# A change to a kernel

A Trainium2 kernel in Tile for eight cores. Each change is traced through the code before it is run; then its result is given, and at the end why.

## The reference

~~~python
import numpy as np
import jax
import jax.numpy as jnp
def _softmax(x, axis=-1):
    return jax.nn.softmax(x, axis=axis)
def _gelu(x):
    return jax.nn.gelu(x, approximate=True)
def _silu(x):
    return jax.nn.silu(x)
def _sigmoid(x):
    return jax.nn.sigmoid(x)
def _layernorm(x, axis=-1, eps=1e-05):
    m = jnp.mean(x, axis=axis, keepdims=True)
    v = jnp.var(x, axis=axis, keepdims=True)
    return (x - m) / jnp.sqrt(v + eps)
def _scatter_add(tgt, idx, src, axis=0):
    return tgt.at[idx].add(src)
def _segment_sum(src, seg, n):
    return jax.ops.segment_sum(src, seg, n)
kernel_name = 'mk_audio_tower_d1_tok_audfeat1024_r4_bc4ad7'
def setup_float32(seed: int=0):
    np.random.seed(seed)
    _w = jnp.asarray
    def _rec_inputs():
        import jax
        import jax.numpy as jnp
        _rk = jax.random.key(0)
        x = 0.00021031 + 1.00007 * jax.random.normal(jax.random.fold_in(_rk, 1), (16, 750, 256), jnp.float32)
        return x
    x = _rec_inputs()
    def _L0_tok_setup():
        import jax, jax.numpy as jnp
        import numpy as np
        DB4_DEC_LO = np.array([-0.010597401784997278, 0.032883011666982945, 0.030841381835986965, -0.18703481171888114, -0.02798376941698385, 0.6308807679295904, 0.7148465705525415, 0.23037781330885523], dtype=np.float64)
        NUM_LEVELS = 2
        def _afb1d_low(y, h0):
            B, D, N = y.shape
            L = h0.shape[0]
            outsize = (N + L - 1) // 2
            p = 2 * (outsize - 1) - N + L
            yp = jnp.pad(y, ((0, 0), (0, 0), (p // 2, p - p // 2)))
            k = jnp.broadcast_to(h0[None, None, :], (D, 1, L))
            return jax.lax.conv_general_dilated(yp, k, window_strides=(2,), padding='VALID', dimension_numbers=('NCH', 'OIH', 'NCH'), feature_group_count=D)
        key = jax.random.key(0)
        x = jax.random.normal(key, (8, 1024, 256), dtype=jnp.float32)
        h0 = jnp.asarray(DB4_DEC_LO[::-1].copy(), dtype=jnp.float32)
        return {'x': x, 'h0': h0}
    _L0_tok_all = _L0_tok_setup()
    _L0_tok_in = {k: v for k, v in _L0_tok_all.items() if k in ('h0',)}
    del _L0_tok_all
    def _L0_attn_setup():
        import jax, jax.numpy as jnp
        import numpy as np
        NUM_HEADS = 32
        EPS = 1e-15
        key = jax.random.key(0)
        k1, k2, k3, k4 = jax.random.split(key, 4)
        B, N, C = (8, 1024, 256)
        x = jax.random.normal(k1, (B, N, C), dtype=jnp.float32)
        qkv_weight = jax.random.normal(k2, (3 * C, C), dtype=jnp.float32) * C ** (-0.5)
        proj_weight = jax.random.normal(k3, (C, C), dtype=jnp.float32) * C ** (-0.5)
        proj_bias = jax.random.normal(k4, (C,), dtype=jnp.float32) * 0.01
        return {'x': x, 'qkv_weight': qkv_weight, 'proj_weight': proj_weight, 'proj_bias': proj_bias}
    _L0_attn_all = _L0_attn_setup()
    _L0_attn_in = {k: v for k, v in _L0_attn_all.items() if k in ('qkv_weight', 'proj_weight', 'proj_bias')}
    del _L0_attn_all
    def _L0_ffn_setup():
        import jax, jax.numpy as jnp
        import numpy as np
        B, S, H, E = (2, 2048, 256, 8)
        SCALE = 0.5
        key = jax.random.key(0)
        k1, k2 = jax.random.split(key)
        x = jax.random.normal(k1, (B, S, H), dtype=jnp.float32)
        gate_w = jax.random.normal(k2, (E, H), dtype=jnp.float32) * 0.02
        coeff = SCALE * (1.0 + 0.05 * jnp.arange(E, dtype=jnp.float32))
        expert_w = coeff[:, None, None] * jnp.eye(H, dtype=jnp.float32)
        return {'x': x, 'gate_w': gate_w, 'expert_w': expert_w}
    _L0_ffn_all = _L0_ffn_setup()
    _L0_ffn_in = {k: v for k, v in _L0_ffn_all.items() if k in ('gate_w', 'expert_w')}
    del _L0_ffn_all
    return {'x': x, 'L0_tok_h0': _L0_tok_in['h0'], 'L0_attn_qkv_weight': _L0_attn_in['qkv_weight'], 'L0_attn_proj_weight': _L0_attn_in['proj_weight'], 'L0_attn_proj_bias': _L0_attn_in['proj_bias'], 'L0_ffn_gate_w': _L0_ffn_in['gate_w'], 'L0_ffn_expert_w': _L0_ffn_in['expert_w']}
def reference_float32(x, L0_tok_h0, L0_attn_qkv_weight, L0_attn_proj_weight, L0_attn_proj_bias, L0_ffn_gate_w, L0_ffn_expert_w):
    import jax
    import jax.numpy as jnp
    def _L0_tok_ref(x, h0):
        import jax, jax.numpy as jnp
        import numpy as np
        DB4_DEC_LO = np.array([-0.010597401784997278, 0.032883011666982945, 0.030841381835986965, -0.18703481171888114, -0.02798376941698385, 0.6308807679295904, 0.7148465705525415, 0.23037781330885523], dtype=np.float64)
        NUM_LEVELS = 2
        def _afb1d_low(y, h0):
            B, D, N = y.shape
            L = h0.shape[0]
            outsize = (N + L - 1) // 2
            p = 2 * (outsize - 1) - N + L
            yp = jnp.pad(y, ((0, 0), (0, 0), (p // 2, p - p // 2)))
            k = jnp.broadcast_to(h0[None, None, :], (D, 1, L))
            return jax.lax.conv_general_dilated(yp, k, window_strides=(2,), padding='VALID', dimension_numbers=('NCH', 'OIH', 'NCH'), feature_group_count=D)
        y = jnp.swapaxes(x, 1, 2)
        for _ in range(NUM_LEVELS):
            y = _afb1d_low(y, h0)
        return jnp.swapaxes(y, 1, 2)
    def _L0_attn_ref(x, qkv_weight, proj_weight, proj_bias):
        import jax, jax.numpy as jnp
        import numpy as np
        NUM_HEADS = 32
        EPS = 1e-15
        B, N, C = x.shape
        H = NUM_HEADS
        D = C // H
        qkv = jax.nn.relu(jnp.einsum('bnc,oc->bno', x, qkv_weight))
        qkv = qkv.reshape(B, N, 3, H, D)
        q, k, v = (qkv[:, :, 0], qkv[:, :, 1], qkv[:, :, 2])
        v_pad = jnp.concatenate([v, jnp.ones((B, N, H, 1), dtype=v.dtype)], axis=-1)
        vk = jnp.einsum('bnhe,bnhd->bhed', v_pad.astype(jnp.float32), k.astype(jnp.float32))
        vk_q = jnp.einsum('bhed,bnhd->bnhe', vk, q.astype(jnp.float32))
        proj_input = (vk_q[..., :D] / (vk_q[..., D:] + EPS)).astype(qkv.dtype)
        proj_input = proj_input.reshape(B, N, C)
        y = jnp.einsum('bnc,oc->bno', proj_input, proj_weight) + proj_bias
        return y
    def _L0_ffn_ref(x, gate_w, expert_w):
        import jax, jax.numpy as jnp
        import numpy as np
        B, S, H, E = (2, 2048, 256, 8)
        SCALE = 0.5
        scores = jnp.einsum('bsh,eh->bse', x, gate_w)
        chosen = jnp.argmax(scores, axis=-1)
        onehot = jax.nn.one_hot(chosen, gate_w.shape[0], dtype=x.dtype)
        expert_out = jnp.einsum('bsh,efh->bsef', x, expert_w)
        return x + jnp.einsum('bsef,bse->bsf', expert_out, onehot)
    h = _L0_tok_ref(x, L0_tok_h0)
    h = h + _L0_attn_ref(_layernorm(h, axis=-1), L0_attn_qkv_weight, L0_attn_proj_weight, L0_attn_proj_bias)
    h = h + _L0_ffn_ref(_layernorm(h, axis=-1), L0_ffn_gate_w, L0_ffn_expert_w)
    return h
_drawn_inputs = setup_float32
def setup_float32(seed=0):
    import zlib
    import numpy as np
    out = dict(_drawn_inputs(seed))
    spreads = {}
    factors = {'L0_attn_proj_bias': 6.347, 'L0_ffn_gate_w': 2.9}
    for name, (base, spread) in spreads.items():
        noise = np.random.default_rng([zlib.crc32(name.encode()), seed]).standard_normal(out[name].shape)
        drawn = base * np.exp(spread * noise) if base else spread * noise
        out[name] = jnp.asarray(drawn.astype(out[name].dtype))
    for name, factor in factors.items():
        out[name] = (out[name] * factor).astype(out[name].dtype)
    return out
def setup_inputs():
    return {k: jnp.asarray(v).astype(jnp.bfloat16) for k, v in setup_float32(0).items()}
def reference(**inputs):
    out = reference_float32(**{k: v.astype(jnp.float32) for k, v in inputs.items()})
    return jax.tree.map(lambda v: v.astype(jnp.bfloat16), out)
~~~

## The kernel

This version passes the check below.

~~~python
import concourse.bass as bass
from concourse import mybir
from concourse.libnrt import (
    PhysicalAddress,
    get_dma_mask_from_physical,
    logical_to_physical_core_id,
)
BF = mybir.dt.bfloat16
F32 = mybir.dt.float32
U32 = mybir.dt.uint32
ACTF = mybir.ActivationFunctionType
ALU = mybir.AluOpType
GROUPS = [list(range(8))]
EPS_LN = 1e-5
EPS_ATT = 1e-15
NB = 2
TN = 384
ORDER = """
bd1:V bd2:V bd3:V bd4:V bd5:V ws:A wta:P wtb:P wT:A g1:G bd6:V conv0:P io:A hT0:A hsq0:V conv1:P
hT1:A q0:P stA:P qq0:V q1:P hsq1:A msA:A vrA:V gs:V stB:P qq1:A msB:A kv0:P lnA:A vrB:V wes0:V kk0:A
wes1:V kv1:P rrA:A gt:P gT:V weta:P lnB:A kk1:A rrB:A vo0:V vo1:V kv2:P r1A:A wetb:P r1B:A esB:V
ks0:P esA:V kk2:A weT:A vk0:P ks1:P dm0:V dm1:V vo2:A de0:P wpt:P ld0:A vm0:V de1:P vk1:P wpT:V gp:P
vm1:V nu0:P spA:P rd0:A at0:V bi0:P ld1:A gP:V rd1:A nu1:P at1:V spB:P bi1:P scA:P pr0:P mxA:V miA:V
scB:P pr1:P h10:A ohA:V gmA:A h11:A mk0a:P mxB:V miB:V mk0b:P re0:P gmB:A xm0a:V hq0:A xm0b:V rn0:A
mk01:P re1:P g2:G ex0a:P ixB:V ib2:P hq1:A xm01:V ib1:P mq20:V ex0b:P s2:P mq21:V rn1:A ex01:P
xm20:V ex20:P g3:V gl:A xm21:V ex21:P mq10:V gr:A o0:V xm10:V re2:P mq11:V xm11:V ex10:P rn2:A o2:V
ex11:P o1:V
""".split()
def input_shard_spec():
    every = ("core_a", "core_b", "hbm")
    return {
        "x": (every, None, None),
        "L0_attn_qkv_weight": (every, None),
        "L0_ffn_expert_w": (every, None, None),
    }
def windows(ap, n, step, width):
    return bass.AP(ap.tensor, ap.offset, [list(ap.ap[0]), [step, n], [1, width]])
def bc(ap, dim, n):
    shape = list(ap.shape)
    assert shape[dim] == 1, shape
    shape[dim] = n
    return ap.broadcast_to(shape)
def kernel(tc, ins, outs):
    nc = tc.nc
    x = ins["x"]
    out = outs[0]
    V, A, P, T, S = nc.vector, nc.scalar, nc.gpsimd, nc.tensor, nc.sync
    with (
        tc.sbuf_pool(name="const", bufs=1) as cp,
        tc.psum_pool(name="psh", bufs=2) as psh,
        tc.psum_pool(name="psr", bufs=5) as psr,
        tc.psum_pool(name="psw", bufs=1) as psw,
    ):
        def ps(shape, dt=F32):
            return psr.tile(shape, dt, tag="ps", name="ps")
        def sb(name, shape, dt=BF):
            return cp.tile(shape, dt, name=name)
        wall = sb("wall", [128, 2, 768])
        weall = sb("weall", [128, 8, 512])
        oall = sb("oall", [128, 3, 8, 256])
        o = sb("o", [128, 3, 256])
        with (
            tc.collective(replica_groups=GROUPS, shared_outs=[wall[:], weall[:], oall[:]], sems=5) as cc,
        ):
            with tc.manual_schedule(engines={mybir.EngineType.PE, mybir.EngineType.Activation, mybir.EngineType.DVE, mybir.EngineType.SP}):
                body(tc, nc, ins, cc, sb, ps, psh, psw, wall, weall, o)
            dst = out[:, :, :].rearrange("b i f -> (b i) f").rearrange("(r k p) f -> p k r f", k=3, p=128)
            for arm in tc.SwitchCoreId([mybir.EngineType.Pool, mybir.EngineType.SP]):
                rank = arm.logical % 8
                node = arm.node_id_4
                def phys(r):
                    return logical_to_physical_core_id(arm.logical - rank + r, node, trn_type="TRN2")
                sems = cc.sems[2:5]
                if rank:
                    pa = PhysicalAddress.from_phys(phys(0), node_id=node)
                    mask = get_dma_mask_from_physical(phys(rank), phys(0))
                    for k in TILES:
                        cc.remote_dma(oall[:, k, rank, :], o[:, k, :], remote_sem=sems[k], pid=pa.pnc, routing_id=pa.rid, dma_engine_mask=mask)
                else:
                    total = sum(bin(get_dma_mask_from_physical(phys(r), phys(0))).count("1") for r in range(1, 8))
                    for k in TILES:
                        cc.wait_inc(sems[k], total, acquire=[oall[:, k, :, :]])
                        S.dma_start(out=dst[:, k, 0, :], in_=o[:, k, :])
                        S.dma_start(out=dst[:, k, 1:8, :], in_=oall[:, k, 1:8, :])
FILL = dict(s.split(":") for s in """
wtb:3 conv0:13 conv1:2 q0:4 vk0:1 nu1:2 scB:1
""".split())
TILES = sorted(range(3), key=lambda k: [s.startswith(f"o{k}:") for s in ORDER].index(True))
def body(tc, nc, ins, cc, sb, ps, psh, psw, wall, weall, o):
    x = ins["x"]
    V, A, P, T, S = nc.vector, nc.scalar, nc.gpsimd, nc.tensor, nc.sync
    def copy(e, dst, src):
        (A.copy if e == "A" else V.tensor_copy)(dst, src)
    A.preload_act_table_set("natural_log_exp_and_others")
    ones = sb("ones", [128, 192])
    V.memset(ones[:], 1.0)
    w_nat = sb("w_nat", [96, 256])
    S.dma_start(out=w_nat[:], in_=ins["L0_attn_qkv_weight"][:, :])
    h0p = sb("h0p", [128, 16])
    V.memset(h0p[:, 0:4], 0.0)
    V.memset(h0p[:, 12:16], 0.0)
    S.dma_start(out=h0p[:, 4:12], in_=bc(ins["L0_tok_h0"][:].unsqueeze(0), 0, 128))
    xs = [sb(f"x{b}", [128, 5, 256]) for b in range(NB)]
    xl = sb("xl", [110, NB, 256])
    S.dma_start(out=xs[0][:], in_=x[0, 0:640, :].rearrange("(c p) d -> p c d", p=128))
    S.dma_start(out=xl[:], in_=x[:, 640:750, :].rearrange("b p d -> p b d"))
    S.dma_start(out=xs[1][:], in_=x[1, 0:640, :].rearrange("(c p) d -> p c d", p=128))
    we_nat = sb("we_nat", [128, 2, 256])
    wp_nat = sb("wp_nat", [128, 2, 256])
    g_nat = sb("g_nat", [128, 256])
    V.memset(g_nat[:], 0.0)
    bias = sb("bias", [128, 256])
    V.memset(bias[:], 0.0)
    def late_loads():
        V.memset(wp_nat[:, 0, 0:2], 0.0)
        S.dma_start(out=wp_nat[:], in_=ins["L0_attn_proj_weight"][:, :].rearrange("(t p) c -> p t c", p=128))
        S.dma_start(out=we_nat[:], in_=ins["L0_ffn_expert_w"][0, :, :].rearrange("(t p) c -> p t c", p=128))
        S.dma_start(out=g_nat[0:8, :], in_=ins["L0_ffn_gate_w"][:, :])
        S.dma_start(out=bias[0:1, :], in_=ins["L0_attn_proj_bias"][:].unsqueeze(0))
    ident = sb("ident", [128, 128])
    P.affine_select(out=ident[:], in_=ones[:, 0:128], pattern=[[-1, 128]], compare_op=ALU.is_equal, fill=0.0, base=0, channel_multiplier=1)
    ident_eps = sb("ident_eps", [128, 128])
    P.tensor_scalar(ident_eps[:], ident[:], EPS_ATT, None, ALU.mult)
    bm0, bmask = sb("bm0", [128, 128]), sb("bmask", [128, 128])
    P.affine_select(out=bm0[:], in_=ones[:, 0:128], pattern=[[-8, 16], [0, 8]], compare_op=ALU.is_ge, fill=0.0, base=0, channel_multiplier=1)
    P.affine_select(out=bmask[:], in_=bm0[:], pattern=[[8, 16], [0, 8]], compare_op=ALU.is_ge, fill=0.0, base=7, channel_multiplier=-1)
    iota8 = sb("iota8", [128, 1, 8], U32)
    P.iota(iota8[:, 0, :], [[1, 8]], base=0, channel_multiplier=0)
    oc = sb("oc", [128, 1])
    V.memset(oc[:], 1.0 / 256)
    eps = sb("eps", [128, 1], F32)
    V.memset(eps[:], EPS_LN)
    gT = sb("gT", [128, 2, 10])
    V.memset(gT[:, :, 0:1], 1.0 / 256)
    phase = sb("phase", [128, 4])
    with nc.allow_low_precision(reason="a sum of zeros and a one"):
        V.tensor_reduce(phase[:], ident[:].rearrange("p (a r) -> p r a", r=4), mybir.AxisListType.X, ALU.add)
        quarter = sb("quarter", [128, 42])
        V.memset(quarter[:], 0.0)
        V.tensor_reduce(quarter[:, 5:37], ident[:].rearrange("p (a r) -> p a r", r=4), mybir.AxisListType.X, ALU.add)
    warm_ps = psw.tile([128, 512], F32, name="warm_ps")
    def warm(n, cols=512):
        for _ in range(n):
            T.matmul(warm_ps[:, 0:cols], ones[:, 0:128], ones[:, 0:1].broadcast_to([128, cols]), start=True, stop=True)
    warm(3)
    steps = {}
    def step(f):
        steps[f.__name__] = f
        return f
    def each(*tags):
        def deco(f):
            for t in tags:
                steps[f"{f.__name__}{t}"] = lambda e, t=t: f(e, t)
            return f
        return deco
    R = {}
    R["band"] = sb("band", [128, 37])
    @step
    def bd1(e):
        R["hr"] = sb("hr", [128, 5, 4], F32)
        V.tensor_tensor(R["hr"][:], windows(h0p[:, 2:14], 5, 2, 4), bc(phase[:].unsqueeze(1), 1, 5), ALU.mult)
    @step
    def bd2(e):
        R["ev"] = sb("ev", [128, 5], F32)
        V.tensor_reduce(R["ev"][:], R["hr"][:], mybir.AxisListType.X, ALU.add)
    @step
    def bd3(e):
        R["pt"] = sb("pt", [128, 6, 5], F32)
        V.tensor_tensor(R["pt"][:], windows(h0p[:], 6, 2, 5), bc(R["ev"][:, ::-1].unsqueeze(1), 1, 6), ALU.mult)
    @step
    def bd4(e):
        R["taps"] = sb("taps", [128, 6])
        with nc.allow_low_precision(reason="the filter in the inputs' type"):
            V.tensor_reduce(R["taps"][:], R["pt"][:], mybir.AxisListType.X, ALU.add)
    @step
    def bd5(e):
        R["pb"] = sb("pb", [128, 37, 6])
        V.tensor_tensor(R["pb"][:], windows(quarter[:], 37, 1, 6), bc(R["taps"][:].unsqueeze(1), 1, 37), ALU.mult)
    @step
    def bd6(e):
        with nc.allow_low_precision(reason="at most one term is not zero"):
            V.tensor_reduce(R["band"][:], R["pb"][:], mybir.AxisListType.X, ALU.add)
        late_loads()
    def row_sum(e, out, src, acc, bias=0.0):
        with nc.allow_low_precision(reason="means, an operand of the PE"):
            if e == "A":
                A.activation(out, src, ACTF.Copy, scale=-1.0 / 256, bias=bias, accum_out=acc)
            else:
                V.tensor_scalar(out, src, -1.0 / 256, 256 * bias, ALU.mult, ALU.add, accum_out=acc)
    nmw = sb("nmw", [96, 1])
    junk = sb("junk", [128, 4, 256])
    @step
    def ws(e):
        row_sum(e, junk[0:96, 0, :], w_nat[:], nmw[:])
    @step
    def wta(e):
        R["wt"] = ps([128, 2, 96])
        for c in range(2):
            T.matmul(R["wt"][:, c, :], w_nat[:, c * 128:(c + 1) * 128], ident[0:96, 0:96], start=(c == 0), stop=False, skip_group_check=True)
    @step
    def wtb(e):
        for c in range(2):
            T.matmul(R["wt"][:, c, :], bc(nmw[:], 1, 128), ident[0:96, 0:96], start=False, stop=(c == 1), skip_group_check=True)
    @step
    def wT(e):
        R["wT"] = sb("wT", [128, 2, 96])
        copy(e, R["wT"][:], R["wt"][:])
    @step
    def g1(e):
        d = wall[:].rearrange("p c (r j) -> p c r j", r=8)
        inc = cc.remote_dma_broadcast_einops(d, R["wT"][:], remote_sem=cc.sems[0], repeat="R p c j -> S p c R j")
        cc.wait_inc(cc.sems[0], inc, acquire=[wall[:]])
    @step
    def wpt(e):
        R["wpt"] = ps([128, 2, 256], BF)
        for c in range(2):
            for t in range(2):
                T.transpose(R["wpt"][:, c, t * 128:(t + 1) * 128], wp_nat[:, t, c * 128:(c + 1) * 128], ident[:])
    @step
    def wpT(e):
        R["wpT"] = sb("wpT", [128, 2, 256])
        copy(e, R["wpT"][:], R["wpt"][:])
    nme = sb("nme", [128, 2])
    @each(0, 1)
    def wes(e, t):
        row_sum(e, junk[:, 1 + t, :], we_nat[:, t, :], nme[:, t:t + 1], -1.0 / 65536)
    @step
    def weta(e):
        R["wet"] = ps([128, 2, 256])
        for c in range(2):
            for t in range(2):
                p = R["wet"][:, c, t * 128:(t + 1) * 128]
                T.matmul(p, we_nat[:, t, c * 128:(c + 1) * 128], ident[:], start=(c == 0 and t == 0), stop=False, skip_group_check=True)
                if c == t:
                    T.matmul(p, ident[:], ident[:], start=False, stop=False, skip_group_check=True)
    @step
    def wetb(e):
        for c in range(2):
            for t in range(2):
                T.matmul(R["wet"][:, c, t * 128:(t + 1) * 128], bc(nme[:, t:t + 1], 1, 128), ident[:], start=False, stop=(c == 1 and t == 1), skip_group_check=True)
    @step
    def weT(e):
        R["weT"] = sb("weT", [128, 512])
        copy(e, R["weT"][:], R["wet"][:].rearrange("p c f -> p (c f)"))
    @step
    def g2(e):
        inc = cc.remote_dma_broadcast_einops(weall[:], R["weT"][:], remote_sem=cc.sems[1], repeat="R p f -> S p R f")
        cc.wait_inc(cc.sems[1], inc, acquire=[weall[:]])
    gn = sb("gn", [128, 1])
    @step
    def gs(e):
        row_sum(e, junk[:, 3, :], g_nat[:], gn[:])
    @step
    def gt(e):
        R["gt"] = p = ps([128, 2, 9])
        for c in range(2):
            cs = slice(c * 128, (c + 1) * 128)
            T.matmul(p[:, c, 0:8], g_nat[:, cs], ident[:, 0:8], start=(c == 0), stop=False, skip_group_check=True)
            T.matmul(p[:, c, 0:8], bc(gn[:], 1, 128), ident[:, 0:8], start=False, stop=False, skip_group_check=True)
            T.matmul(p[:, c, 8:9], bias[:, cs], ident[:, 0:1], start=False, stop=(c == 1), skip_group_check=True)
    steps["gT"] = lambda e: copy(e, gT[:, :, 1:10], R["gt"][:])
    @step
    def gp(e):
        R["gp"] = p = ps([128, 2, 9])
        for c in range(2):
            for f in range(2):
                T.matmul(p[:, c, :], wp_nat[:, f, c * 128:(c + 1) * 128], gT[:, f, 0:9], start=(c == 0 and f == 0), stop=(c == 1 and f == 1), skip_group_check=True)
    @step
    def gP(e):
        R["gP"] = sb("gP", [128, 2, 9])
        copy(e, R["gP"][:], R["gp"][:])
    h1 = sb("h1", [128, 2, TN])
    h1sq = sb("h1sq", [128, 2, TN])
    def new(name, b, shape, dt=BF):
        R[f"{name}{b}"] = sb(f"{name}_{b}", shape, dt)
        return R[f"{name}{b}"]
    @each(0, 1)
    def conv(e, b):
        R[f"hps{b}"] = hps = psh.tile([128, 2, 192], F32, name="hps")
        for c in range(6):
            src, K = (xs[b][:, c, :], 128) if c < 5 else (xl[:, b, :], 110)
            w = min(37, 192 - 32 * c)
            for g in range(2):
                T.matmul(hps[:, g, 32 * c:32 * c + w], src[:, g * 128:(g + 1) * 128], R["band"][0:K, 0:w], start=(c == 0 and g == 0), stop=False, skip_group_check=True)
    hT_ = sb("hT", [128, 2, TN])
    hsq_ = sb("hsq", [128, 2, TN])
    def cols(b):
        return slice(b * 192, (b + 1) * 192)
    @each(0, 1)
    def hT(e, b):
        copy(e, hT_[:, :, cols(b)], R[f"hps{b}"][:])
    @each(0, 1)
    def hsq(e, b):
        d = hsq_[:, :, cols(b)]
        if e == "A":
            A.activation(d, R[f"hps{b}"][:], ACTF.Square)
        else:
            V.tensor_tensor(d, hT_[:, :, cols(b)], hT_[:, :, cols(b)], ALU.mult)
    SPAN = {"A": (0, 1), "B": (1, 3)}
    rr_, r1_, es_ = sb("rr", [128, 3], F32), sb("r1", [128, 4]), sb("es", [128, 4])
    def tok(k):
        return slice(k * 128, (k + 1) * 128)
    def moments(p, k0, k1, a, a2):
        for k in range(k0, k1):
            for j, src in enumerate((a, a2)):
                for c in range(2):
                    T.matmul(p[:, j, k - k0:k - k0 + 1], src[:, c, tok(k)], oc[:], start=(c == 0), stop=(c == 1))
    @each("A", "B")
    def st(e, s):
        k0, k1 = SPAN[s]
        R[f"st{s}"] = p = ps([128, 2, k1 - k0])
        moments(p, k0, k1, hT_, hsq_)
    @each("A", "B")
    def ms(e, s):
        n = SPAN[s][1] - SPAN[s][0]
        A.activation(new("ms", s, [128, n], F32)[:], R[f"st{s}"][:, 0, :], ACTF.Square)
    @each("A", "B")
    def vr(e, s):
        n = SPAN[s][1] - SPAN[s][0]
        d = new("vr", s, [128, n], F32)
        if n == 1:
            V.tensor_scalar(d[:], R["stA"][:, 1, :], R["msA"][:], R["msA"][:], ALU.max, ALU.subtract)
        else:
            V.scalar_tensor_tensor(d[:], R[f"ms{s}"][:], -1.0, R[f"st{s}"][:, 1, :], ALU.mult, ALU.add)
            V.tensor_scalar(d[:], d[:], 0.0, None, ALU.max)
    @each("A", "B")
    def ln(e, s):
        n = SPAN[s][1] - SPAN[s][0]
        A.activation(new("ln", s, [128, n], F32)[:], R[f"vr{s}"][:], ACTF.Ln, bias=eps[:])
    @each("A", "B")
    def rr(e, s):
        A.activation(rr_[:, slice(*SPAN[s])], R[f"ln{s}"][:], ACTF.Exp, scale=-1.0)
    @each("A", "B")
    def r1(e, s):
        if s == "A":
            A.activation(r1_[:, 0:1], R["lnA"][:], ACTF.Exp, scale=-0.5)
        else:
            A.activation(r1_[0:64, 1:4:2], R["lnB"][0:64, :], ACTF.Exp, scale=-0.5)
            A.activation(r1_[64:128, 2:4], R["lnB"][64:128, :], ACTF.Exp, scale=-0.5)
    @each("A", "B")
    def es(e, s):
        if s == "A":
            V.scalar_tensor_tensor(es_[:, 0:1], R["vrA"][:], EPS_LN, r1_[:, 0:1], ALU.add, ALU.mult)
        else:
            V.scalar_tensor_tensor(es_[:, 1:3], bc(R["vrB"][:, 0:1], 1, 2), EPS_LN, r1_[:, 1:3], ALU.add, ALU.mult)
            V.scalar_tensor_tensor(es_[:, 3:4], R["vrB"][:, 1:2], EPS_LN, r1_[:, 3:4], ALU.add, ALU.mult)
    V.memset(r1_[:], 0.0)
    SEGS = [[(0, slice(0, 128), slice(0, 128)), (1, slice(0, 64), slice(128, 192))], [(1, slice(64, 128), slice(0, 64)), (2, slice(0, 128), slice(64, 192))]]
    kk_, vv_ = sb("kk", [128, 3, 256]), sb("vv", [128, 3, 256])
    @each(0, 1, 2)
    def kv(e, t):
        R[f"kv{t}"] = p = ps([128, 512])
        for c in range(2):
            T.matmul(p[:], hT_[:, c, tok(t)], wall[:, c, 256:768], start=(c == 0), stop=(c == 1))
    def relu(e, d, s):
        if e == "A":
            A.activation(d, s, ACTF.Relu)
        else:
            V.tensor_scalar(d, s, 0.0, None, ALU.max)
    for b in range(NB):
        new("lden", b, [128, 2, 192], F32)
        new("rden", b, [128, 2, 192], F32)
    @each(0, 1, 2)
    def kk(e, t):
        relu(e, kk_[:, t, :], R[f"kv{t}"][:, 0:256])
    @each(0, 1, 2)
    def vo(e, t):
        d, s, r = vv_[:, t, :], R[f"kv{t}"][:, 256:512], rr_[:, t:t + 1]
        if e == "A":
            A.activation(d, s, ACTF.Relu, scale=r)
        else:
            V.tensor_scalar(d, s, r, 0.0, ALU.mult, ALU.max)
    @each(0, 1)
    def q(e, b):
        R[f"q{b}"] = p = ps([128, 2, 192])
        for g in range(2):
            for c in range(2):
                T.matmul(p[:, g, :], wall[:, c, g * 128:(g + 1) * 128], hT_[:, c, cols(b)], start=(c == 0), stop=(c == 1))
    @each(0, 1)
    def qq(e, b):
        relu(e, new("qq", b, [128, 2, 192])[:], R[f"q{b}"][:])
    @each(0, 1)
    def ks(e, b):
        R[f"ks{b}"] = p = ps([128, 2, 1])
        for g in range(2):
            for i, (t, rows, _) in enumerate(SEGS[b]):
                T.matmul(p[:, g, :], kk_[:, t, g * 128:(g + 1) * 128], r1_[:, t + b:t + b + 1], start=(i == 0), stop=(i == 1))
    @each(0, 1)
    def dm(e, b):
        V.tensor_tensor(new("dm", b, [128, 2, 128])[:], bc(bmask[:].unsqueeze(1), 1, 2), bc(R[f"ks{b}"][:], 2, 128), ALU.mult)
    @each(0, 1)
    def vk(e, b):
        R[f"vk{b}"] = p = ps([128, 2, 128])
        first = R.setdefault("vk_first", b) == b
        segs = sorted(SEGS[b], key=lambda s: (s[0] == 1) == first)
        for i, (t, rows, _) in enumerate(segs):
            for g in range(2):
                T.matmul(p[:, g, :], kk_[rows, t, g * 128:(g + 1) * 128], vv_[rows, t, g * 128:(g + 1) * 128], start=(i == 0 and g == 0), stop=(i == 1), skip_group_check=True)
    @each(0, 1)
    def vm(e, b):
        V.tensor_tensor(new("vm", b, [128, 2, 128])[:], R[f"vk{b}"][:], bc(bmask[:].unsqueeze(1), 1, 2), ALU.mult)
    @each(0, 1)
    def de(e, b):
        R[f"de{b}"] = p = ps([128, 2, 192])
        for g in range(2):
            for i, (t, rows, to) in enumerate(SEGS[b]):
                T.matmul(p[:, g, to], bc(es_[:, t + b:t + b + 1], 1, 128), ident_eps[:, rows], start=(g == 0 and i == 0), stop=False, skip_group_check=True)
        for g in range(2):
            T.matmul(p[:, g, :], R[f"dm{b}"][:, g, :], R[f"qq{b}"][:, g, :], start=False, stop=(g == 1), skip_group_check=True)
    @each(0, 1)
    def ld(e, b):
        A.activation(R[f"lden{b}"][:], R[f"de{b}"][:], ACTF.Ln)
    @each(0, 1)
    def rd(e, b):
        A.activation(R[f"rden{b}"][:], R[f"lden{b}"][:], ACTF.Exp, scale=-1.0)
    @each(0, 1)
    def nu(e, b):
        R[f"nu{b}"] = p = ps([128, 2, 192])
        for g in range(2):
            T.matmul(p[:, g, :], R[f"vm{b}"][:, g, :], R[f"qq{b}"][:, g, :], start=True, stop=True)
    at_ = sb("at", [128, 2, TN])
    @each(0, 1)
    def at(e, b):
        V.tensor_tensor(at_[:, :, cols(b)], R[f"nu{b}"][:], R[f"rden{b}"][:], ALU.mult)
    @each(0, 1)
    def bi(e, b):
        for g in range(2):
            T.matmul(R[f"hps{b}"][:, g, :], bias[:, g * 128:(g + 1) * 128], ones[:, 0:192], start=False, stop=False, skip_group_check=True)
    @each(0, 1)
    def pr(e, b):
        for f in range(2):
            for c in range(2):
                T.matmul(R[f"hps{b}"][:, f, :], R["wpT"][:, c, f * 128:(f + 1) * 128], at_[:, c, cols(b)], start=False, stop=(f == 1 and c == 1), skip_group_check=True)
    def h1_out(e, b):
        copy(e, h1[:, :, cols(b)], R[f"hps{b}"][:])
    for b in range(NB):
        steps[f"h1{b}"] = lambda e, b=b: h1_out(e, b)
    @each(0, 1)
    def hq(e, b):
        if e == "A":
            A.activation(h1sq[:, :, cols(b)], R[f"hps{b}"][:], ACTF.Square)
        else:
            (P if e == "Q" else V).tensor_tensor(h1sq[:, :, cols(b)], h1[:, :, cols(b)], h1[:, :, cols(b)], ALU.mult)
    oh = sb("oh", [128, 1, 8])
    r2 = sb("r2", [128, 3], F32)
    @each("A", "B")
    def sp(e, s):
        k0, k1 = SPAN[s]
        R[f"sc{s}"] = p = ps([128, k1 - k0, 9])
        for k in range(k0, k1):
            for c in range(2):
                T.matmul(p[:, k - k0, :], hT_[:, c, tok(k)], gT[:, c, 0:9], start=(k == k0 and c == 0), stop=False, skip_group_check=True)
                T.matmul(p[:, k - k0, :], bc(gT[:, c, 9:10], 1, 128), gT[:, c, 0:9], start=False, stop=False, skip_group_check=True)
    @each("A", "B")
    def sc(e, s):
        k0, k1 = SPAN[s]
        for k in range(k0, k1):
            for c in range(2):
                T.matmul(R[f"sc{s}"][:, k - k0, :], at_[:, c, tok(k)], R["gP"][:, c, :], start=False, stop=(k == k1 - 1 and c == 1), skip_group_check=True)
    @each("A", "B")
    def mx(e, s):
        n = SPAN[s][1] - SPAN[s][0]
        d = new("mx", s, [128, n, 8], F32)
        for k in range(n):
            V.max(d[:, k, :], R[f"sc{s}"][:, k, 1:9])
    @each("A", "B")
    def mi(e, s):
        n = SPAN[s][1] - SPAN[s][0]
        d = new("mi", s, [128, n, 8], U32)
        for k in range(n):
            V.max_index(d[:, k, :], R[f"mx{s}"][:, k, :], R[f"sc{s}"][:, k, 1:9])
    steps["ohA"] = lambda e: V.tensor_tensor(oh[:, 0, :], iota8[:, 0, :], bc(R["miA"][:, 0, 0:1], 1, 8), ALU.is_equal)
    ix = sb("ix", [128, 2])
    steps["ixB"] = lambda e: V.tensor_copy(ix[:], R["miB"][:, :, 0])
    each_e = sb("each_e", [128, 8, 128])
    steps["io"] = lambda e: copy(e, each_e[:], bc(iota8[:, 0, :].unsqueeze(2), 2, 128))
    @step
    def s2(e):
        R["s2"] = ps([128, 3])
        for k in range(3):
            for c in range(2):
                T.matmul(R["s2"][:, k:k + 1], h1sq[:, c, tok(k)], oc[:], start=(c == 0), stop=(c == 1))
    gm_, g3_ = sb("gm", [128, 3], F32), sb("g3", [128, 3], F32)
    @each("A", "B")
    def gm(e, s):
        A.activation(gm_[:, slice(*SPAN[s])], R[f"sc{s}"][:, :, 0], ACTF.Square)
    @step
    def g3(e):
        V.scalar_tensor_tensor(g3_[:], gm_[:], -1.0, R["s2"][:], ALU.mult, ALU.add)
        V.tensor_scalar(g3_[:], g3_[:], 0.0, None, ALU.max)
    @step
    def gl(e):
        R["gl"] = sb("gl", [128, 3], F32)
        A.activation(R["gl"][:], g3_[:], ACTF.Ln, bias=eps[:])
    @step
    def gr(e):
        A.activation(r2[:], R["gl"][:], ACTF.Exp, scale=-0.5)
    for k in range(3):
        new("rn", k, [128, 256])
        new("xm", k, [128, 8, 2, 128])
    @each(0, 1, 2)
    def re(e, k):
        R[f"re{k}"] = p = ps([128, 256])
        for c in range(2):
            T.matmul(p[:, c * 128:(c + 1) * 128], h1[:, c, tok(k)], ident[:], start=True, stop=True)
    @each(0, 1, 2)
    def rn(e, k):
        copy(e, R[f"rn{k}"][:], R[f"re{k}"][:])
    PART = {"0a": (0, 2), "0b": (2, 4), "01": (4, 8), "10": (0, 4), "11": (4, 8), "20": (0, 4), "21": (4, 8)}
    @each("0a", "0b", "01")
    def mk(e, kq):
        e0, e1 = PART[kq]
        R[f"mk{kq}"] = p = ps([128, e1 - e0, 128], BF)
        for j in range(e0, e1):
            T.transpose(p[:, j - e0, :], bc(oh[:, 0, j:j + 1], 1, 128), ident[:])
    @each(1, 2)
    def ib(e, k):
        R[f"ib{k}"] = p = ps([128, 1, 128], BF)
        T.transpose(p[:, 0, :], bc(ix[:, k - 1:k], 1, 128), ident[:])
    @each("10", "11", "20", "21")
    def mq(e, kq):
        h = int(kq[1])
        d = new("mk", kq, [128, 4, 128])
        V.tensor_tensor(d[:], bc(R[f"ib{kq[0]}"][:], 1, 4), each_e[:, 4 * h:4 * h + 4, :], ALU.is_equal)
    @each(*PART)
    def xm(e, kq):
        k, (e0, e1) = int(kq[0]), PART[kq]
        V.tensor_tensor(
            R[f"xm{k}"][:, e0:e1, :, :],
            bc(h1[:, :, tok(k)].unsqueeze(1), 1, e1 - e0),
            bc(R[f"mk{kq}"][:].unsqueeze(2), 2, 2),
            ALU.mult,
        )
    @each(*PART)
    def ex(e, kq):
        k, (e0, e1) = int(kq[0]), PART[kq]
        if e0 == 0:
            R[f"ex{k}"] = ps([128, 256])
        for x8 in range(e0, e1):
            for c in range(2):
                T.matmul(R[f"ex{k}"][:], R[f"xm{k}"][:, x8, c, :], weall[:, x8, c * 256:(c + 1) * 256], start=(x8 == 0 and c == 0), stop=(x8 == 7 and c == 1))
    def o_out(e, k):
        V.scalar_tensor_tensor(o[:, k, :], R[f"ex{k}"][:], r2[:, k:k + 1], R[f"rn{k}"][:], ALU.mult, ALU.add)
    for k in range(3):
        steps[f"o{k}"] = lambda e, k=k: o_out(e, k)
    for s in ORDER:
        name, e = s.split(":")
        if name in FILL:
            warm(int(FILL[name]), 128)
        steps.pop(name)(e)
    assert not steps, sorted(steps)
~~~

## The check

Each version is built for the chip and then run in the instruction-level simulator with its race detector on. The run must end, and the outputs must be finite and agree with the reference within bounds. A version can fail by a data race, a semaphore race, a deadlock, NaN or inf, wrong values, a read of memory that it has not written, or a refusal by the build. The simulator fills memory that was never written with NaN and refuses most reads of bytes that still belong to an earlier tile. Tile gives a tile its slot at its first write; tiles of one tag take their slots in the order in which the code first writes them, while other ready work may be reordered; a deadlock over slots is found when the kernel is built.

## Change 1, to the kernel above

~~~diff
--- before.py
+++ after.py
@@ -16,15 +16,15 @@
 NB = 2
 TN = 384
 ORDER = """
-bd1:V bd2:V bd3:V bd4:V bd5:V ws:A wta:P wtb:P wT:A g1:G bd6:V conv0:P io:A hT0:A hsq0:V conv1:P
-hT1:A q0:P stA:P qq0:V q1:P hsq1:A msA:A vrA:V gs:V stB:P qq1:A msB:A kv0:P lnA:A vrB:V wes0:V kk0:A
-wes1:V kv1:P rrA:A gt:P gT:V weta:P lnB:A kk1:A rrB:A vo0:V vo1:V kv2:P r1A:A wetb:P r1B:A esB:V
-ks0:P esA:V kk2:A weT:A vk0:P ks1:P dm0:V dm1:V vo2:A de0:P wpt:P ld0:A vm0:V de1:P vk1:P wpT:V gp:P
-vm1:V nu0:P spA:P rd0:A at0:V bi0:P ld1:A gP:V rd1:A nu1:P at1:V spB:P bi1:P scA:P pr0:P mxA:V miA:V
-scB:P pr1:P h10:A ohA:V gmA:A h11:A mk0a:P mxB:V miB:V mk0b:P re0:P gmB:A xm0a:V hq0:A xm0b:V rn0:A
-mk01:P re1:P g2:G ex0a:P ixB:V ib2:P hq1:A xm01:V ib1:P mq20:V ex0b:P s2:P mq21:V rn1:A ex01:P
-xm20:V ex20:P g3:V gl:A xm21:V ex21:P mq10:V gr:A o0:V xm10:V re2:P mq11:V xm11:V ex10:P rn2:A o2:V
-ex11:P o1:V
+wta:P bd1:V bd2:V bd3:V bd4:V ws:A wtb:P bd5:V bd6:V wT:A conv0:P conv1:P hT0:A hsq0:V g1:G q0:P
+hT1:A hsq1:V stA:P msA:A q1:P qq0:A stB:P vrA:V lnA:A kv0:P msB:A kv1:P rrA:A qq1:V r1A:A kk0:A
+vrB:V lnB:A kk1:A rrB:A wes0:V kv2:P wes1:V vo0:V r1B:A weta:P wetb:P ks0:P kk2:V vo1:A vo2:A weT:A
+ks1:P esA:V esB:V vk0:P dm0:V de0:P ld0:A dm1:V de1:P gs:V gt:P vk1:P vm0:V nu0:P ld1:A rd0:A gT:V
+rd1:A vm1:V wpt:P wpT:A at0:V gp:P nu1:P spB:P gP:V at1:V io:A spA:P scA:P bi0:P pr0:P h10:A mxA:V
+miA:V gmA:A ohA:V scB:P mxB:V miB:V ixB:V bi1:P pr1:P gmB:A mk0a:P xm0a:V mk0b:P xm0b:V mk01:P ib2:P
+xm01:V mq21:V mq20:V g2:G re0:P h11:A hq1:A ex0a:P hq0:Q s2:P g3:V xm20:V ex0b:P xm21:V rn0:A ex01:P
+re1:P gl:A gr:A o0:V ib1:P mq10:V xm10:V gi:A re2:P mq11:V rn1:A ex20:P ex21:P rn2:A ex10:P xm11:V
+ex11:P o1:A o2:V
 """.split()
 def input_shard_spec():
     every = ("core_a", "core_b", "hbm")
@@ -83,7 +83,7 @@
                         S.dma_start(out=dst[:, k, 0, :], in_=o[:, k, :])
                         S.dma_start(out=dst[:, k, 1:8, :], in_=oall[:, k, 1:8, :])
 FILL = dict(s.split(":") for s in """
-wtb:3 conv0:13 conv1:2 q0:4 vk0:1 nu1:2 scB:1
+wtb:3 conv0:13 conv1:2 q0:4 stB:1 ks1:1 nu1:1 ib2:1 ex0a:1
 """.split())
 TILES = sorted(range(3), key=lambda k: [s.startswith(f"o{k}:") for s in ORDER].index(True))
 def body(tc, nc, ins, cc, sb, ps, psh, psw, wall, weall, o):
@@ -495,8 +495,13 @@
     @step
     def gr(e):
         A.activation(r2[:], R["gl"][:], ACTF.Exp, scale=-0.5)
+    sd = sb("sd", [128, 1], F32)
+    @step
+    def gi(e):
+        A.activation(sd[:], R["gl"][:, 1:2], ACTF.Exp, scale=0.5)
     for k in range(3):
-        new("rn", k, [128, 256])
+        if k != 1:
+            new("rn", k, [128, 256])
         new("xm", k, [128, 8, 2, 128])
     @each(0, 1, 2)
     def re(e, k):
@@ -505,6 +510,10 @@
             T.matmul(p[:, c * 128:(c + 1) * 128], h1[:, c, tok(k)], ident[:], start=True, stop=True)
     @each(0, 1, 2)
     def rn(e, k):
+        if k == 1:
+            R["ex1"] = ps([128, 256])
+            A.activation(R["ex1"][:], R["re1"][:], ACTF.Copy, scale=sd[:])
+            return
         copy(e, R[f"rn{k}"][:], R[f"re{k}"][:])
     PART = {"0a": (0, 2), "0b": (2, 4), "01": (4, 8), "10": (0, 4), "11": (4, 8), "20": (0, 4), "21": (4, 8)}
     @each("0a", "0b", "01")
@@ -534,12 +543,15 @@
     @each(*PART)
     def ex(e, kq):
         k, (e0, e1) = int(kq[0]), PART[kq]
-        if e0 == 0:
+        if e0 == 0 and k != 1:
             R[f"ex{k}"] = ps([128, 256])
         for x8 in range(e0, e1):
             for c in range(2):
-                T.matmul(R[f"ex{k}"][:], R[f"xm{k}"][:, x8, c, :], weall[:, x8, c * 256:(c + 1) * 256], start=(x8 == 0 and c == 0), stop=(x8 == 7 and c == 1))
+                T.matmul(R[f"ex{k}"][:], R[f"xm{k}"][:, x8, c, :], weall[:, x8, c * 256:(c + 1) * 256], start=(k != 1 and x8 == 0 and c == 0), stop=(x8 == 7 and c == 1), skip_group_check=k == 1)
     def o_out(e, k):
+        if k == 1:
+            A.activation(o[:, 1, :], R["ex1"][:], ACTF.Copy, scale=r2[:, 1:2])
+            return
         V.scalar_tensor_tensor(o[:, k, :], R[f"ex{k}"][:], r2[:, k:k + 1], R[f"rn{k}"][:], ALU.mult, ALU.add)
     for k in range(3):
         steps[f"o{k}"] = lambda e, k=k: o_out(e, k)
~~~

### Trace

1. Hunks in order.
   - `ORDER` is re-sequenced. Engines change for ws/wT-era neighbours, `hsq1`, `qq0`, `qq1`, `kk2`, `vo1`, `wpT` and `o1`; `hq0:Q` now runs on Pool; `gi` is new.
   - `FILL` moves warm matmuls (bank `warm_ps` only).
   - `gi` adds `sd` [128,1] F32, read from `R["gl"][:, 1:2]`.
   - `rn1` in SBUF disappears; `rn` for k=1 now makes `R["ex1"]` in tag `ps` and writes it from ScalarE.
   - `ex` for k=1 makes no tile and uses `start=False` throughout.
   - `o_out` for k=1 is a ScalarE Copy with `scale=r2[:, 1:2]`.

2. Are all names present once, and does each FILL name exist? The FILL names wtb, conv0, conv1, q0, stB, ks1, nu1, ib2 and ex0a are all in ORDER. `gi` is registered by `@step`. `rn1` and `o1` remain. `steps.pop` finds each, and `assert not steps` holds, because every old step reappears along with `gi`.

3. Does any step read before its writer, first part? `wta` needs only `w_nat` and `ident`; `wtb` comes after `ws:A` (`nmw`). `conv0` follows `bd6`. `hsq0:V` and `hsq1:V` read `hT_`, after `hT0:A` and `hT1:A`. `q0` follows `g1`, whose `wait_inc` acquires `wall`. `stA` and `stB` follow both squares. `vrA` follows `msA`, `lnA` follows `vrA`, and `rrA` and `r1A` follow `lnA`. `vo0` follows `rrA`; `vo1:A` and `vo2:A` follow `rrB` and use Relu with a [128,1] F32 scale. `wes0` follows `late_loads` inside `bd6`. Closed for this stretch.

4. Middle stretch. `ks0` reads kk 0 and 1 and r1_ columns 0 and 1; `kk1` and `r1B` precede it. `ks1` reads kk 1 and 2 and columns 2 and 3; `kk2:V` precedes it. `de0` follows `esA`, `esB`, `dm0`, `qq0`. `vk0` follows `vo1`; `vk1` follows `vo2`. `vk_first` is still 0, since `vk0` comes first. `gp` follows `gT`; `scA` follows `gP` and `at0`; `scB` follows `at1`. `pr0` follows `wpT`. Nothing is read early.

5. Last stretch. `xm0a` follows `h10` and `mk0a`. `mq21` and `mq20` follow `io` and `ib2`. `re1` covers columns 128–255, which span both blocks, and `h11` precedes it. `s2` follows `hq1:A` and `hq0:Q`. `g3` follows `gmA` and `gmB`. `ex0a` follows `g2`, which acquires `weall`. `xm11` comes after `ex10`, but `ex10` reads only experts 0–3, written by `xm10`. `ex11` follows `xm11`. Order is sound.

6. Is `hq0:Q` legal on Pool? It takes the branch `(P if e == "Q" else V).tensor_tensor(h1sq..., h1..., h1..., ALU.mult)`, with SBUF bf16 operands only. The Trainium skill's PSUM page bars GpSimd from PSUM, and none is touched here. Its dependence on `h10:A` and the read by `s2` are ordinary tile dependences.

7. Slots of `ps` (5 banks), numbered by first write: wt1 q0:2 stA3 q1:4 stB5 kv0:6 kv1:7 kv2:8 wet9 ks0:10 ks1:11 vk0:12 de0:13 de1:14 gt15 vk1:16 nu0:17 wpt18 gp19 nu1:20 scB21 scA22 mk0a23 mk0b24 mk01:25 ib2:26 re0:27 ex0:28 s2:29 re1:30 ib1:31 re2:32 ex1:33 ex2:34. Does any tile wait on a reader issued later? With rotation, tile n waits for n−5.
   - First: kv0(6) waits on `wT`, kv1(7) on `qq0`, kv2(8) on `msA`/`vrA`, wet(9) on `qq1`. All are earlier.
   - Middle: de0(13) waits on `kk2`/`vo2`, de1(14) on `weT`, gt(15) on `dm0`, vk1(16) on `dm1`, nu0(17) on `vm0`, wpt(18) on `ld0`, gp(19) on `ld1`, nu1(20) on `gT`, scB(21) on `vm1`, scA(22) on `at0`. All are earlier.
   - Last: re0(27) waits on `gmA`/`miA`/`ohA`'s inputs, ex0(28) on `xm0a`, s2(29) on `xm0b`, re1(30) on `xm01`, ib1(31) on `mq20`, re2(32) on `rn0`, ex1(33) on `o0`, ex2(34) on `g3`. All are earlier.

   No cycle, even with five banks.

8. The seed is the main suspicion. `A.activation(R["ex1"][:], R["re1"][:], ACTF.Copy, scale=sd[:])` writes PSUM, then every `ex1` matmul has `start=False`. The Trainium skill's PSUM page says ScalarE writes leave the written bits unchanged, and a matmul without the first flag adds where the bit is set and overwrites where it is clear. So is the bit set on all 256 columns and 128 partitions of the bank?

9. Follow the bank. Tile 33 rotates onto tile 28, `ex0`. `ex0`'s first matmul had `start=(k != 1 and x8 == 0 and c == 0)`, true only at x8=0, c=0, writing [128,256]; x8=0, c=1 through x8=7, c=1 had start False over the same 256 columns. After ex0 the bits of columns 0–255 are set in all four quadrants. Tile 33 has the same shape, at the same bank start. Nothing else writes that bank in between: tiles 29–32 use the other four, and warm matmuls use `warm_ps`. So x8=0, c=0 of ex10 adds onto the seed, as do the middle trip and x8=7, c=1.

10. Correction to a step 1 label: `ws:A` was already on ScalarE, so only its position changed. `wT` also stays on A. Nothing follows from it.

11. Would another bank break it? At `rn1`, tiles 30, 31 and 32 may still be held; 28 and 29 are freed by `o0` and `g3`. `s2` writes three single columns with repeated start, so its bank would lose the seed. A tile of `re` ends with a start on columns 128–255 only, so it would lose columns 0–127. The outcome therefore rests on rotation. The allocator itself is not printed; first-write order is given, and with five slots in order this lands on ex0. This stays the residual risk.

12. Operands and ordering of the seed. The write is 4-byte F32 into PSUM, which the PSUM page permits for ScalarE. `sd` is written by `gi:A`, before `rn1:A`, with the dependence through the tile. `gl[:, 1:2]` is tile 1's column, as in `r2[:, 1:2]`. ex10 on PE depends on the ACT write by tile tracking, and `rn1` waits for `o0`'s read of the old tile. `re1` is a different bank.

13. Arithmetic: sd = exp(0.5·ln(v+eps)) and r2 = exp(−0.5·ln(v+eps)). o1 = r2·(h1·sd + ex) = h1 + r2·ex, the old formula, with F32 in place of a bf16 `rn1`. `skip_group_check=k == 1` covers the missing start. Copy, Exp and Square are already in use under the loaded table.

14. `TILES` is now 0, 1, 2 from the `o0`, `o1`, `o2` positions. `sems[k]` is indexed by k on both sender and receiver, so they stay matched. `rn1` removal leaves no reader, as `o_out` returns early for k=1. SBUF shrinks.

15. Weighing: the only serious candidate is wrong values from a clear written bit under the seed. The riskiest access is ex10's first `start=False` matmul; it is closed by ex0's `R[f"ex{k}"] = ps([128, 256])` five tiles earlier, whose single start and full-width writes leave all 256 columns set. The forecast is a pass, with F as the remaining risk.

Verdict before the run: it passes the check (chance of passing: 80 in 100).

### Result

The version gave wrong values.

~~~text
AssertionError: relative error 2.320913e-01 > 2e-2
assert 0.23209133036585566 < 0.02
~~~

## Trying a fix

The message gives a relative error of 0.232 against a bound of 0.02, and names no tile. `rn1` seeds `R["ex1"]` from ScalarE, which sets no written bit, and the change makes every `ex1` matmul `start=False`. `g3` frees `s2`'s bank before `o0` frees `ex0`'s, so `ex1` likely takes the former. There each one-column start cleared the whole bank's bits, leaving only column 2 set. `ex10` then overwrites nearly all of `h1*sd`. With h1 near unit size the output is about 2.5*h1, so losing h1 in one tile of three gives 0.4*sqrt(1/3) = 0.231. A repair must set all 256 columns' bits in whichever bank is given. One full-width starting matmul before the seed does that; ScalarE then replaces its data.

~~~diff
--- before.py
+++ after.py
@@ -513,4 +513,5 @@
         if k == 1:
             R["ex1"] = ps([128, 256])
+            T.matmul(R["ex1"][:], ones[:, 0:128], ones[:, 0:1].broadcast_to([128, 256]), start=True, stop=True)
             A.activation(R["ex1"][:], R["re1"][:], ACTF.Copy, scale=sd[:])
             return
~~~

The added matmul covers 128 partitions and 256 columns, so every bit under the seed is set whatever bank is chosen. The ScalarE write follows it by the tile's write dependence and leaves the bits alone; `ex10` then adds. The slot's release needs only `g3` or `o0`, both earlier, so no new cycle appears, and no bank is added. The remaining risk is a second numeric fault in the new order, weighed low because the predicted error matches the message. Chance of passing: 91 in 100.

The patched version passed the check.

The pass confirms that bits set by the tile's own full-width matmul keep the seed; the patched version was not run on a chip. It does not show which bank `ex1` had taken, which the cause marked as likely. The forecast's "needs only `g3` or `o0`" is too narrow: `ib1`'s slot is free after `mq11`, also earlier. Its "A repair must set all 256 columns' bits" is too strict: h1 could also be added after evacuation, as it was from `rn1` before the change. The patch cures the fault with one added matmul, which needs the slot ahead of `ex20`.

## Why change 1 failed

The rule is from the Trainium skill's page "PSUM — Partial Sum Buffer": ScalarE writes leave the written bits alone, and only TensorE instructions change them. A chip would be harmed too wherever the bank's bits are clear: wrong numbers, no error. Not run there. In the passing kernel `ex1` opened with a start, and h1 was added from `rn1` in SBUF.

The trace in hindsight. Steps 8 and 9 raised the right suspicion, then step 9 closed it with "Tile 33 rotates onto tile 28". The tile numbers recount correctly, but strict rotation over five slots was assumed. Tile takes slots from a free pool at first write, and first-write order does not say which free slot is taken; step 11 noted this risk and still let the bank of `ex0` decide.

By `rn1` other tenants have had all their reads issued. `ib2` and `ib1` are 2-byte transposes, which clear the bank's bits, and `re0` restarts at column 128; step 11 had already named the harm in `s2`'s bank. Any of these loses some or all of the seed. The printed code showed that no line of tile `ex1` set its bits ahead of the first `ex10` matmul. Had the bank been that of `ex0`, the page's rule would have kept the seed, so the failing run does not support that placement.

Step 10's correction of the `ws` entry is right. Step 12's "`rn1` waits for `o0`'s read of the old tile" rests on the same assumed placement, as do the waits listed in step 7, though the run did end without a deadlock. Step 13's formula for o1 holds only where the seed survives; the patched version makes it hold and passes. Step 15 repeats the closing of step 9.

To carry over. When a change seeds PSUM from ScalarE or VectorE with anything but zero and accumulates with start False, look for matmuls of that same tile that set the bits of every column in the quadrants used, with no start and no 1- or 2-byte transpose in that bank and those quadrants between them and the accumulation; do not rely on what an earlier tenant left.
